# Splitting the attention exponentials between the Scalar engine and a polynomial on the Vector engine, with reordered probability-times-V products and shared SBUF scratch

A Trainium2 kernel in raw Bass, reviewed for correctness before it was run.

## The reference

~~~python
import numpy as np
import jax
import jax.numpy as jnp
def _softmax(x, axis=-1):
    return jax.nn.softmax(x, axis=axis)
def _gelu(x):
    return jax.nn.gelu(x, approximate=True)
def _silu(x):
    return jax.nn.silu(x)
def _sigmoid(x):
    return jax.nn.sigmoid(x)
def _layernorm(x, axis=-1, eps=1e-05):
    m = jnp.mean(x, axis=axis, keepdims=True)
    v = jnp.var(x, axis=axis, keepdims=True)
    return (x - m) / jnp.sqrt(v + eps)
def _scatter_add(tgt, idx, src, axis=0):
    return tgt.at[idx].add(src)
def _segment_sum(src, seg, n):
    return jax.ops.segment_sum(src, seg, n)
kernel_name = 'mk_seq_postln_d1_jaxref_r8_83fcb6'
def setup_inputs(seed: int=0):
    np.random.seed(seed)
    _w = jnp.asarray
    def _L0_attn_setup():
        import jax, jax.numpy as jnp
        import numpy as np
        HIDDEN = 256
        HEADS = 16
        HEAD_DIM = HIDDEN // HEADS
        B, S = (2, 256)
        key = jax.random.key(seed)
        ks = jax.random.split(key, 9)
        scale = 1.0 / np.sqrt(HIDDEN)
        inp = {'X': jax.random.normal(ks[0], (B, S, HIDDEN), dtype=jnp.float32), 'Wq': jax.random.normal(ks[1], (HIDDEN, HIDDEN), dtype=jnp.float32) * scale, 'bq': jax.random.normal(ks[2], (HIDDEN,), dtype=jnp.float32) * 0.01, 'Wk': jax.random.normal(ks[3], (HIDDEN, HIDDEN), dtype=jnp.float32) * scale, 'bk': jax.random.normal(ks[4], (HIDDEN,), dtype=jnp.float32) * 0.01, 'Wv': jax.random.normal(ks[5], (HIDDEN, HIDDEN), dtype=jnp.float32) * scale, 'bv': jax.random.normal(ks[6], (HIDDEN,), dtype=jnp.float32) * 0.01, 'Wo': jax.random.normal(ks[7], (HIDDEN, HIDDEN), dtype=jnp.float32) * scale, 'bo': jax.random.normal(ks[8], (HIDDEN,), dtype=jnp.float32) * 0.01}
        return inp
    _L0_attn_in = _L0_attn_setup()
    def _L0_ffn_setup():
        import jax, jax.numpy as jnp
        import numpy as np
        HIDDEN = 256
        INTER = 1024
        B, S = (4, 128)
        def _qmatmul(x, w_int8, scale):
            y = jnp.einsum('bsh,ho->bso', x, w_int8.astype(x.dtype))
            return y * scale
        key = jax.random.key(seed)
        ks = jax.random.split(key, 7)
        x = jax.random.normal(ks[0], (B, S, HIDDEN), dtype=jnp.float32)
        w_gate = jax.random.randint(ks[1], (HIDDEN, INTER), -128, 128, dtype=jnp.int32).astype(jnp.int8)
        w_up = jax.random.randint(ks[2], (HIDDEN, INTER), -128, 128, dtype=jnp.int32).astype(jnp.int8)
        w_down = jax.random.randint(ks[3], (INTER, HIDDEN), -128, 128, dtype=jnp.int32).astype(jnp.int8)
        s_gate = jax.random.uniform(ks[4], (INTER,), dtype=jnp.float32) * 0.02 + 0.001
        s_up = jax.random.uniform(ks[5], (INTER,), dtype=jnp.float32) * 0.02 + 0.001
        s_down = jax.random.uniform(ks[6], (HIDDEN,), dtype=jnp.float32) * 0.02 + 0.001
        return {'x': x, 'w_gate': w_gate, 'w_up': w_up, 'w_down': w_down, 's_gate': s_gate, 's_up': s_up, 's_down': s_down}
    _L0_ffn_in = _L0_ffn_setup()
    _d = {'L0_attn_X': _L0_attn_in['X'], 'L0_attn_Wq': _L0_attn_in['Wq'], 'L0_attn_bq': _L0_attn_in['bq'], 'L0_attn_Wk': _L0_attn_in['Wk'], 'L0_attn_bk': _L0_attn_in['bk'], 'L0_attn_Wv': _L0_attn_in['Wv'], 'L0_attn_bv': _L0_attn_in['bv'], 'L0_attn_Wo': _L0_attn_in['Wo'], 'L0_attn_bo': _L0_attn_in['bo'], 'L0_ffn_w_gate': _L0_ffn_in['w_gate'], 'L0_ffn_w_up': _L0_ffn_in['w_up'], 'L0_ffn_w_down': _L0_ffn_in['w_down'], 'L0_ffn_s_gate': _L0_ffn_in['s_gate'], 'L0_ffn_s_up': _L0_ffn_in['s_up'], 'L0_ffn_s_down': _L0_ffn_in['s_down']}
    _x0 = _d['L0_attn_X']
    _d['L0_attn_X'] = jax.random.normal(jax.random.fold_in(jax.random.key(seed), 1), (1, 2048, 256), dtype=_x0.dtype)
    del _x0
    return _d
def reference(L0_attn_X, L0_attn_Wq, L0_attn_bq, L0_attn_Wk, L0_attn_bk, L0_attn_Wv, L0_attn_bv, L0_attn_Wo, L0_attn_bo, L0_ffn_w_gate, L0_ffn_w_up, L0_ffn_w_down, L0_ffn_s_gate, L0_ffn_s_up, L0_ffn_s_down):
    def _L0_attn_ref(X, Wq, bq, Wk, bk, Wv, bv, Wo, bo):
        import jax, jax.numpy as jnp
        import numpy as np
        HIDDEN = 256
        HEADS = 16
        HEAD_DIM = HIDDEN // HEADS
        B, S = (2, 256)
        b, s, _ = X.shape
        Q = X @ Wq + bq
        K = X @ Wk + bk
        V = X @ Wv + bv
        q = Q.reshape(b, s, HEADS, HEAD_DIM).transpose(0, 2, 1, 3)
        k = K.reshape(b, s, HEADS, HEAD_DIM).transpose(0, 2, 1, 3)
        v = V.reshape(b, s, HEADS, HEAD_DIM).transpose(0, 2, 1, 3)
        scores = jnp.einsum('bhqd,bhkd->bhqk', q, k) / np.sqrt(HEAD_DIM)
        attn = jax.nn.softmax(scores, axis=-1)
        out = jnp.einsum('bhqk,bhkd->bhqd', attn, v)
        out = out.transpose(0, 3, 2, 1).reshape(b, s, HEADS * HEAD_DIM)
        return out @ Wo + bo
    def _L0_ffn_ref(x, w_gate, w_up, w_down, s_gate, s_up, s_down):
        import jax, jax.numpy as jnp
        import numpy as np
        HIDDEN = 256
        INTER = 1024
        B, S = (4, 128)
        def _qmatmul(x, w_int8, scale):
            y = jnp.einsum('bsh,ho->bso', x, w_int8.astype(x.dtype))
            return y * scale
        gate = jax.nn.silu(_qmatmul(x, w_gate, s_gate))
        up = _qmatmul(x, w_up, s_up)
        fuse = gate * up
        return _qmatmul(fuse, w_down, s_down)
    x = L0_attn_X
    x = _layernorm(x + _L0_attn_ref(x, L0_attn_Wq, L0_attn_bq, L0_attn_Wk, L0_attn_bk, L0_attn_Wv, L0_attn_bv, L0_attn_Wo, L0_attn_bo), axis=-1)
    x = _layernorm(x + _L0_ffn_ref(x, L0_ffn_w_gate, L0_ffn_w_up, L0_ffn_w_down, L0_ffn_s_gate, L0_ffn_s_up, L0_ffn_s_down), axis=-1)
    return x
_drawn_inputs = setup_inputs
def setup_inputs(seed=0):
    import zlib
    import numpy as np
    out = dict(_drawn_inputs(seed))
    spreads = {}
    factors = {'L0_attn_bq': 55.313, 'L0_attn_bk': 64.0, 'L0_attn_bv': 3.789, 'L0_attn_bo': 4.056}
    for name, (base, spread) in spreads.items():
        noise = np.random.default_rng([zlib.crc32(name.encode()), seed]).standard_normal(out[name].shape)
        drawn = base * np.exp(spread * noise) if base else spread * noise
        out[name] = jnp.asarray(drawn.astype(out[name].dtype))
    for name, factor in factors.items():
        out[name] = (out[name] * factor).astype(out[name].dtype)
    return out
~~~

## The kernel before

This version passed the check below.

Parts that the change does not touch are left out, as marked.

~~~python
import numpy as np
import concourse.bass as bass
from concourse import mybir
from contextlib import ExitStack
def layer_program(nc, X, Wq, bq, Wk, bk, Wv, bv, Wo, bo, w_gate, w_up, w_down, s_gate, s_up, s_down, out):
    f32, f32r, bf16 = mybir.dt.float32, mybir.dt.float32r, mybir.dt.bfloat16
    i8, i32 = mybir.dt.int8, mybir.dt.int32
    ALU = mybir.AluOpType
    ACT = mybir.ActivationFunctionType
    AXX = mybir.AxisListType.X
    MAX_ACROSS = bass.bass_isa.ReduceOp.max
    P = 128
    S, HID = X.shape[1], X.shape[2]
    NH = 16
    HD = HID // NH
    INTER = s_gate.shape[0]
    KO = HID // P
    TT = S // P
    CW = 512
    CH = S // CW
    TPC = TT // CH
    MT = INTER // P
    HPB = P // HD
    NQ = 4
    QUADS = NH // NQ
    STEPS = CH * QUADS
    UPS = TT
    UW = CW // HD
    SHIFT_ROWS = 2
    PROD = 1 + SHIFT_ROWS
    ROWS = PROD + 3 * HD
    HALF = 64
    VW = HD + 1
    NSLOT = 2
    SCALE = float(HD) ** -0.5
    SAFE = 40.0
    EPS = 1e-5
    with ExitStack() as ctx:
        arena_at = (nc.sbuf_base + 63) // 64 * 64
        place_at = [arena_at]
        def place(name, shape, dt, at=None):
            size = int(np.prod(shape[1:])) * {f32: 4, f32r: 4, i32: 4, bf16: 2, i8: 1}[dt]
            where = place_at[0] if at is None else at
            if at is None:
                place_at[0] += (size + 63) // 64 * 64
            return nc.alloc_sbuf_tensor_at(name, shape, dt, offset=where)
        def region(size):
            at = place_at[0]
            place_at[0] += size
            return at
        KB = 1024
        x_tok = place("x_tok", [P, TT, HID], f32)
        gate8 = place("gate8", [P, KO, INTER // 4], i32)
        up8 = place("up8", [P, KO, INTER // 4], i32)
        down8 = place("down8", [P, MT, HID // 4], i32)
# ... lines 56 to 70 left out
        bound_neg = place("bound_neg", [P, 1], f32)
        exact_flag = place("exact_flag", [P, 1], i32)
        row_max = place("row_max", [P, STEPS, NQ * TPC], f32)
        shift = place("shift", [HALF, SHIFT_ROWS, CW], f32r)
        shift_rest = place("shift_rest", [HALF, CW], f32)
        den = place("den", [P, KO, UW], f32)
        stats = place("stats", [P, TT, 6], f32)
        mean_var = place("mean_var", [P, TT, 2], f32)
        var_eps = place("var_eps", [P, TPC], f32)
        rstd = place("rstd", [P, TT], f32)
        neg_mean = place("neg_mean", [P, TT], f32)
        warm = place("warm", [P, TPC], f32)
        minus_half = place("minus_half", [P, TPC], f32)
        at = place_at[0]
        v_all = place("v_all", [P, TT, NH, VW], f32)
        w_raw = place("w_raw", [P, 3, KO * HID], f32, at)
        x_by = x_tok[:].rearrange("p (j c) n -> p j c n", c=CH)
        at_parts = region(32 * KB)
        k_part = [place(f"k_part{i}", [P, 2, S], f32r, at_parts + 16 * KB * i) for i in range(KO)]
        wd = place("wd", [P, MT, HID], f32r, at_parts + 16 * KB)
        r_tmp = place("r_tmp", [P, TPC, HID], f32, at_parts + 24 * KB)
        out_tmp = place("out_tmp", [P, TPC, HID], f32, at_parts + 28 * KB)
        at = region(32 * KB)
        qy = place("qy", [P, CH, KO, 2, CW], f32r, at)
        at = region(48 * KB)
        k_stack = [place(f"k_stack{i}", [P, 2, S], f32r, at + 16 * KB * i) for i in range(QUADS - 1)]
        k_stack.append(place("k_stack3", [P, 2, S], f32r, at_parts))
        squares = place("squares", [P, 4, S], bf16, at + 16 * KB)
        w_hi = place("w_hi", [P, 3, KO, HID], f32r, at + 32 * KB)
        w_lo = place("w_lo", [P, 3, KO, HID], f32r, at + 38 * KB)
        wg = place("wg", [P, KO, INTER], f32r, at)
        wu = place("wu", [P, KO, INTER], f32r, at + 8 * KB)
        h_hi = place("h_hi", [P, MT, CW], f32r, at + 16 * KB)
        h_lo = place("h_lo", [P, MT, CW], f32r, at + 32 * KB)
        at = region(8 * KB)
        q_slot = [place(f"q_slot{i}", [P, 2, CW], f32r, at + 4 * KB * i) for i in range(NSLOT)]
        h32 = place("h32", [P, 2, CW], f32, at)
        sg = place("sg", [P, 2, CW], f32, at + 4 * KB)
        at = region(33 * KB)
        probs = place("probs", [P, 3, NQ, CW], f32, at)
        at32 = place("at32", [P, KO, VW, UW], f32, at + 24 * KB)
        attn_q = [place(f"attn_q{i}", [P, HD, UW], f32, at + 29 * KB + 2 * KB * i) for i in range(2)]
        xt_hi = place("xt_hi", [P, KO, S], f32r, at)
        xt_lo = place("xt_lo", [P, KO, S], f32r, at + 16 * KB)
        at_dram = nc.dram_tensor("at_dram", [CH, HD, NH, VW, UW], f32).ap()
        ps = ctx.enter_context(nc.psum_tensor("ps", [P, 8, CW], f32))
        ACC = 6
        def sem(name):
            return ctx.enter_context(nc.semaphore(name))
        x_loaded = [sem(f"x_loaded{c}") for c in range(CH)]
        w_loaded = [sem(f"w_loaded{i}") for i in range(4)]
        bias_loaded = sem("bias_loaded")
        bv_loaded = sem("bv_loaded")
# ... lines 124 to 153 left out
        gen_turned = sem("gen_turned")
        gen_split = sem("gen_split")
        gen_reloaded = sem("gen_reloaded")
        bound_ready = sem("bound_ready")
        bound_zero = sem("bound_zero")
        k_loaded = [sem(f"k_loaded{i}") for i in range(QUADS)]
        q_loaded = [sem(f"q_loaded{i}") for i in range(NSLOT)]
        scores_ready = sem("scores_ready")
        exp_done = sem("exp_done")
        pv_done = sem("pv_done")
        attn_saved = sem("attn_saved")
        at_put = [sem(f"at_put{i}") for i in range(2)]
        at_moved = sem("at_moved")
        den_ready = sem("den_ready")
        attn_scaled = sem("attn_scaled")
        ffn_w_ready = sem("ffn_w_ready")
        bo_added = sem("bo_added")
        wo_psum = sem("wo_psum")
        ln1_sum = sem("ln1_sum")
# ... lines 173 to 200 left out
        FFN_BANK = 7
        SCALE_AT, WO_AT, TURN_AT = 7, 10, 13
        LAST = CH - 1
        QK = [(c, k) for c in range(CH) for k in (0, 2, 1, 3)]
        NQK = len(QK)
        QK_BANKS = 4
        X_BANK = 6
        WARM_BANK, WARM_BEFORE, WARM_BEHIND = 5, 24, 8
        V_BANK = [4, 5, 2, 3, 4, 5, 7, 6]
        NORM_BANK = [6, 7, 0, 1]
        LAST_SQUARES = NQK - 4
        QUERY = 16 * 2 * NQ
        SHIFT = 16 * NQ
        def loaded(s):
            return QUERY + (s // 2) * (QUERY + SHIFT)
        def keys_of(quad):
            return 16 * 2 * NQ * 2 if quad == 0 else 16 * (2 * NQ + 2)
        def part_of(c, k, part):
            if k < 2:
                return qy[:, c, k, part, :]
            return k_part[k - 2][:, part, c * CW:(c + 1) * CW]
        @block.sync
        def _(sp):
            def load_weight(i, w):
                sp.dma_start(w_raw[:, i, :].rearrange("p (k n) -> p k n", k=KO),
                             w.rearrange("(k p) n -> p k n", p=P)).then_inc(w_loaded[i], 16)
            def load_x(j):
                for d in range(CH):
# ... lines 229 to 238 left out
            sp.dma_start(bo_b[:], bo.partition_broadcast(P)).then_inc(bo_loaded, 16)
            sp.dma_start(wo[:], Wo.rearrange("(k p) n -> p k n", p=P)).then_inc(w_loaded[3], 16)
            sp.dma_start(sdown_b[:], s_down.partition_broadcast(P)).then_inc(scales_loaded, 16)
            sp.dma_start(sgate_c[:], s_gate.rearrange("(k p) -> p k", p=P),
# ... lines 243 to 247 left out
            sp.dma_start(down8[:], w_down.rearrange("(k p) n -> p k n", p=P)).then_inc(late_loaded, 16)
            def load_q(s, slot, hh, done):
                h, base, c = NQ * (s % QUADS) + hh, HALF * (hh % 2) + PROD, s // QUADS
                row, ko = HD * (h % HPB), h // HPB
# ... lines 252 to 255 left out
                sp.dma_start(dst[base + 2 * HD:base + 3 * HD, hh // 2, :],
                             src[row:row + HD, c, ko, 1, :]).then_inc(done, 16)
            def load_k(quad, hh, first=0, last=S):
                h, base = NQ * quad + hh, HALF * (hh % 2) + PROD
                row, ko = HD * (h % HPB), h // HPB
                dst, src = k_stack[quad].bitcast(f32), k_part[ko].bitcast(f32)
                sp.dma_start(dst[base:base + 2 * HD, hh // 2, first:last],
                             src[row:row + HD, 0:2, first:last]).then_inc(k_loaded[quad], 16)
                sp.dma_start(dst[base + 2 * HD:base + 3 * HD, hh // 2, first:last],
                             src[row:row + HD, 0, first:last]).then_inc(k_loaded[quad], 16)
            def load_keys(quad):
                ones = k_stack[0].bitcast(f32)
                for half in range(2):
                    at = HALF * half
                    sp.dma_start(k_stack[quad].bitcast(f32)[at:at + PROD, :, :], ones[at:at + PROD, :, :]
                                 ).then_inc(k_loaded[quad], 16)
                for hh in range(NQ):
                    load_k(quad, hh)
# ... lines 274 to 281 left out
            def move_out(s):
                c = s // QUADS
                for hh in range(NQ):
                    sp.dma_start(at_dram[c, :, NQ * (s % QUADS) + hh, :, :].rearrange("r d u -> d r u"),
                                 attn_q[s % 2][32 * hh:32 * hh + VW, :, :]).then_inc(at_put[s % 2], 16)
            def move_in(c):
                for i in range(2):
                    sp.wait_ge(at_put[i], 16 * NQ * (QUADS // 2) * (c + 1))
                if c:
                    sp.wait_ge(wo_psum, 2 * c)
# ... lines 292 to 307 left out
            load_keys(1)
            sp.wait_ge(v_psum, TT // 2)
            load_keys(2)
            for quad in range(2):
                sp.wait_ge(k_loaded[quad], keys_of(quad))
            load_keys(3)
            sp.wait_ge(flag_ready, 1)
            need_exact = sp.value_load(exact_flag[0:1, 0:1], min_val=0, max_val=1)
            with sp.If(need_exact > 0):
                sp.wait_ge(q_loaded[0], QUERY)
                for s in range(STEPS):
                    if s:
                        sp.wait_ge(gen_max, s * NQ * TPC + 2)
                    load_queries(s, 0, gen_loaded)
                sp.wait_ge(gen_max, STEPS * NQ * TPC + 2)
                load_queries(0, 0, gen_reloaded)
                sp.wait_ge(gen_split, 3)
# ... lines 325 to 327 left out
            for s in range(STEPS):
                if s + NSLOT < STEPS:
                    sp.wait_ge(scores_ready, 2 * UPS * (s + 1))
                    load_queries(s + NSLOT, s % NSLOT, q_loaded[s % NSLOT])
                    load_shift(s + NSLOT, s % NSLOT, q_loaded[s % NSLOT])
# ... lines 333 to 348 left out
        def _(pool):
            steps = [0]
            def then(instruction):
                steps[0] += 1
                instruction.then_inc(pool_step, 1)
                pool.wait_ge(pool_step, steps[0])
            then(nc.gpsimd.memset(ident[:], 0.0))
            nc.gpsimd.affine_select(out=ident[:], in_=ident[:], compare_op=ALU.not_equal, fill=1.0, base=0,
# ... lines 357 to 362 left out
            nc.gpsimd.memset(minus_half[:], -0.5).then_inc(warm_ready, 1)
            pool.wait_ge(warm_ready, 1)
            for half in range(2):
                nc.gpsimd.memset(k_stack[0].bitcast(f32)[HALF * half:HALF * half + PROD, :, :], 1.0
                                 ).then_inc(ones_ready, 1)
                pool.wait_ge(ones_ready, half + 1)
            pool.wait_ge(w_ready, 3)
            nc.gpsimd.memset(v_all[:, :, :, HD:VW], 1.0).then_inc(v_ones, 1)
            for n in range(LAST_SQUARES):
                c, k = QK[n]
                part = part_of(c, k, 0).bitcast(f32)
                pool.wait_ge(hi_ready, n + 1)
                nc.gpsimd.tensor_tensor(squares[:, k, c * CW:(c + 1) * CW], part, part, ALU.mult
                                        ).then_inc(squares_pool, 1)
            pool.wait_ge(norms_ready, 3)
            nc.gpsimd.partition_all_reduce(norm_all[:], norm_qk[:], P, MAX_ACROSS).then_inc(norms_reduced, 1)
            pool.wait_ge(bo_loaded, 16)
            pool.wait_ge(xt_ready, 2 * CH)
            for t in range(0, TT, 2):
                nc.gpsimd.tensor_tensor(x_tok[:, t:t + 2, :], x_tok[:, t:t + 2, :],
                                        bo_b[:].unsqueeze(1).to_broadcast([P, 2, HID]), ALU.add
                                        ).then_inc(bo_added, 1)
            def ln1_power(c):
                pool.wait_ge(ln1_var, c + 1)
                nc.gpsimd.tensor_tensor(rstd[:, TPC * c:TPC * (c + 1)], var_eps[:], minus_half[:], ALU.pow
                                        ).then_inc(ln1_rstd, 1)
            pool.wait_ge(late_loaded, 16 * 3)
            for c in range(LAST):
                ln1_power(c)
            pool.wait_ge(scores_ready, 2 * UPS * (STEPS - QUADS + 1))
            nc.gpsimd.tensor_copy(wg[:], gate8[:].bitcast(i8)).then_inc(ffn_w_ready, 1)
            nc.gpsimd.tensor_copy(wu[:], up8[:].bitcast(i8)).then_inc(ffn_w_ready, 1)
            for quad in range(2, QUADS):
                pool.wait_ge(k_loaded[quad], keys_of(quad))
            nc.gpsimd.tensor_copy(wd[:], down8[:].bitcast(i8)).then_inc(ffn_w_ready, 1)
            ln1_power(LAST)
            for c in range(LAST):
                pool.wait_ge(ln2_var, c + 1)
                nc.gpsimd.tensor_tensor(rstd[:, 0:TPC], var_eps[:], minus_half[:], ALU.pow).then_inc(ln2_rstd, 1)
            pool.wait_ge(down_free, 2 * LAST + 1)
            nc.gpsimd.tensor_tensor(r_tmp[:, 0:2, :], r_tmp[:, 0:2, :], x_by[:, 0:2, LAST, :], ALU.add
                                    ).then_inc(tail_sum, 1)
            for b in range(2):
                pool.wait_ge(ln2_var, LAST + b + 1)
                nc.gpsimd.tensor_tensor(rstd[:, 2 * b:2 * b + 2], var_eps[:, 2 * b:2 * b + 2],
                                        minus_half[:, 0:2], ALU.pow).then_inc(ln2_rstd, 1)
        @block.scalar
        def _(act):
            for d in range(2, CH):
                act.dma_start(x_tok[UW * d:UW * (d + 1), 0:TPC, :], x_view[0, d]).then_inc(x_loaded[0], 16)
            act.dma_start(w_raw[:, 0, :].rearrange("p (k n) -> p k n", k=KO),
                          Wq.rearrange("(k p) n -> p k n", p=P)).then_inc(w_loaded[0], 16)
            act.dma_start(bq_c[:], bq.rearrange("(k p) -> p k", p=P),
                          allow_slow_non_contiguous=True).then_inc(bias_loaded, 16)
            act.dma_start(bk_c[:], bk.rearrange("(k p) -> p k", p=P),
                          allow_slow_non_contiguous=True).then_inc(bias_loaded, 16)
            act.wait_ge(warm_ready, 1)
            nc.scalar.activation(warm[:], minus_half[:], ACT.Exp).then_inc(warm_ready, 1)
            def hi_of_w(i):
                act.wait_ge(w_loaded[i], 16)
                nc.scalar.copy(w_hi[:, i, :, :], w_raw[:, i, :].rearrange("p (k n) -> p k n", k=KO)
                               ).then_inc(w_hi_ready, 1)
            def hi_of_x(c):
                for ko in range(KO):
                    t = KO * c + ko
                    act.wait_ge(xt_psum, t + 1)
                    nc.scalar.copy(xt_hi[:, ko, c * CW:(c + 1) * CW], ps[:, X_BANK + ko, :]
                                   ).then_inc(xt_hi_ready, 1)
# ... lines 431 to 433 left out
            hi_of_w(2)
            for n, (c, k) in enumerate(QK):
                b_c = bq_c if k < 2 else bk_c
                if n == 0:
                    act.wait_ge(bias_loaded, 16 * 2)
                act.wait_ge(proj_psum, n + 1)
                nc.scalar.activation(part_of(c, k, 0), ps[:, n % QK_BANKS, :], ACT.Identity,
                                     bias=b_c[:, k % 2:k % 2 + 1]).then_inc(hi_ready, 1)
                if n >= LAST_SQUARES:
                    act.wait_ge(hi_ready, n + 1)
                    nc.scalar.activation(squares[:, k, c * CW:(c + 1) * CW], part_of(c, k, 0).bitcast(f32), ACT.Square
                                         ).then_inc(squares_act, 1)
                if n % 4 == 1 and c + 1 < CH:
                    hi_of_x(c + 1)
            act.wait_ge(v_psum, TT // 2)
            for g in range(2 * UPS * STEPS):
                u, p = g // 2, g % 2
                ring = g % 3
                act.wait_ge(scores_ready, g + 1)
                if p == 0 and u >= 3:
                    act.wait_ge(pv_done, u - 2)
                nc.scalar.activation(
                    probs[:, u % 3, 2 * p:2 * p + 2, :].rearrange("p a b -> p (a b)"),
                    ps[:, 2 * ring:2 * ring + 2, :].rearrange("p a b -> p (a b)"),
                    ACT.Exp, bias=0.0, scale=SCALE).then_inc(exp_done, 1)
            act.wait_ge(warm_ready, 2)
            nc.scalar.activation(warm[:], minus_half[:], ACT.Silu)
            act.wait_ge(scales_loaded, 16 * 3)
            def h_high(u):
                act.wait_ge(gate_up_free, u + 1)
                nc.scalar.copy(h_hi[:, u % MT, :], h32[:, u % 2, :]).then_inc(h_hi_ready, 1)
            for u in range(CH * MT):
                act.wait_ge(gate_up_psum, u + 1)
                if u >= 2:
                    act.wait_ge(gate_up_free, u - 1)
                nc.scalar.activation(sg[:, u % 2, :], ps[:, u % 2, :], ACT.Silu, scale=sgate_c[:, u % MT:u % MT + 1]
                                     ).then_inc(silu_done, 1)
                if u % MT:
                    h_high(u - 1)
                if u % MT == MT - 1:
                    h_high(u)
            act.wait_ge(stored, 16 * CH * LAST)
            for b in range(2):
                i = 2 * b
                act.wait_ge(tail_mean, b + 1)
                nc.scalar.activation(out_tmp[:, i, :], r_tmp[:, i, :], ACT.Identity, scale=rstd[:, i:i + 1],
                                     bias=neg_mean[:, i:i + 1]).then_inc(tail_scaled, 1)
                act.wait_ge(ln2_ready, LAST + b + 1)
                act.wait_ge(tail_scaled, b + 1)
                for d in range(2, CH):
                    act.dma_start(out_view[LAST, d, :, i:i + 2, :], out_tmp[UW * d:UW * (d + 1), i:i + 2, :]
                                  ).then_inc(stored, 16)
        @block.vector
        def _(dve):
            steps = [0]
            def then(instruction):
                steps[0] += 1
                instruction.then_inc(dve_step, 1)
                dve.wait_ge(dve_step, steps[0])
            nc.vector.memset(shift[:].bitcast(i32), 0).then_inc(zero_ready, 1)
            for slot in range(NSLOT):
                for half in range(2):
                    nc.vector.memset(q_slot[slot][HALF * half:HALF * half + PROD, :, :].bitcast(i32), 0
                                     ).then_inc(zero_ready, 1)
            def lo_of_w(i):
                dve.wait_ge(w_hi_ready, i + 1)
                nc.vector.tensor_tensor(w_lo[:, i, :, :], w_raw[:, i, :].rearrange("p (k n) -> p k n", k=KO),
                                        w_hi[:, i, :, :].bitcast(f32), ALU.subtract).then_inc(w_ready, 1)
            def lo_of_x(c):
                for ko in range(KO):
                    dve.wait_ge(xt_hi_ready, KO * c + ko + 1)
                    nc.vector.tensor_tensor(xt_lo[:, ko, c * CW:(c + 1) * CW], ps[:, X_BANK + ko, :],
                                            xt_hi[:, ko, c * CW:(c + 1) * CW].bitcast(f32), ALU.subtract
                                            ).then_inc(xt_ready, 1)
            lo_of_w(0)
# ... lines 509 to 523 left out
            dve.wait_ge(norms_ready, 2)
            nc.vector.tensor_tensor(norm_qk[:], norm_max[:, 0:2], norm_max[:, 2:4], ALU.max).then_inc(norms_ready, 1)
            def save_v(p):
                dve.wait_ge(v_psum, p + 1)
                nc.vector.tensor_tensor(
                    v_all[:, 2 * p:2 * p + 2, :, 0:HD],
                    ps[:, V_BANK[p], :].rearrange("p (t h d) -> p t h d", t=2, d=HD),
                    bv_b[:].rearrange("p (h d) -> p h d", d=HD).unsqueeze(1).to_broadcast([P, 2, NH, HD]),
                    ALU.add).then_inc(v_ready, 1)
            dve.wait_ge(bv_loaded, 16)
            for p in range(3):
                save_v(p)
            dve.wait_ge(norms_reduced, 1)
            then(nc.vector.tensor_tensor(norm_sum[:], norm_all[:, 0:1], norm_all[:, 1:2], ALU.add))
            nc.vector.tensor_scalar(bound_neg[:], norm_sum[:], -0.51, None, ALU.mult).then_inc(norms_ready, 1)
            then(nc.vector.tensor_scalar(norm_ok[:], norm_sum[:], 0.51 * SCALE, SAFE, ALU.mult, ALU.is_le))
            nc.vector.tensor_scalar(exact_flag[:], norm_ok[:], -1.0, 1.0, ALU.mult, ALU.add).then_inc(flag_ready, 1)
            def write_bound(slot):
                for half in range(2):
                    row = q_slot[slot][HALF * half:HALF * half + 1, :, :]
                    nc.vector.tensor_scalar(row, row.bitcast(f32), bound_neg[HALF * half:HALF * half + 1, 0:1], None,
                                            ALU.add).then_inc(bound_ready, 1)
            dve.wait_ge(zero_ready, 1 + 2 * NSLOT)
            dve.wait_ge(norms_ready, 4)
# ... lines 548 to 553 left out
            with dve.If(need_exact > 0):
# ... lines 555 to 560 left out
                with dve.Fori(0, STEPS) as s:
                    for i in range(NQ * TPC):
                        dve.wait_ge(gen_scores, s * NQ * TPC + i + 1)
                        nc.vector.reduce_max(row_max[:, bass.ds(s, 1), i], ps[:, 4 * (i % 2):4 * (i % 2) + 4, :]
                                             .rearrange("p a b -> p (a b)"), AXX).then_inc(gen_max, 1)
                dve.wait_ge(gen_turned, TPC)
                turned = ps[0:HALF, 0, :]
                nc.vector.tensor_scalar(shift[:, 0, :], turned, -1.0, None, ALU.mult).then_inc(gen_split, 1)
                dve.wait_ge(gen_split, 1)
                nc.vector.scalar_tensor_tensor(shift_rest[:], turned, -1.0, shift[:, 0, :].bitcast(f32), ALU.mult,
                                               ALU.subtract).then_inc(gen_split, 1)
                dve.wait_ge(gen_split, 2)
                nc.vector.tensor_copy(shift[:, 1, :], shift_rest[:]).then_inc(gen_split, 1)
            def save_attn(s):
                dve.wait_ge(pv_done, UPS * (s + 1))
                if s >= 2:
                    dve.wait_ge(at_put[s % 2], 16 * NQ * (s // 2))
                nc.vector.tensor_copy(attn_q[s % 2][:], ps[:, ACC, :].rearrange("p (u r) -> p r u", r=HD)
                                      ).then_inc(attn_saved, 1)
# ... lines 580 to 604 left out
            def ln1_scale(c):
                dve.wait_ge(ln1_rstd, c + 1)
                for j in range(TPC):
                    t = TPC * c + j
                    nc.vector.tensor_scalar(x_by[:, j, c, :], x_by[:, j, c, :], mean_var[:, t, 0:1], rstd[:, t:t + 1],
                                            ALU.subtract, ALU.mult).then_inc(ln1_ready, 1)
            def ln1_parts(c, ko):
                bank = FFN_BANK if c < LAST else 6 + ko
                dve.wait_ge(yt_psum, KO * c + ko + 1)
                nc.vector.tensor_copy(qy[:, c, ko, 0, :], ps[:, bank, :]).then_inc(yt_hi_ready, 1)
                dve.wait_ge(yt_hi_ready, KO * c + ko + 1)
                nc.vector.tensor_tensor(qy[:, c, ko, 1, :], ps[:, bank, :], qy[:, c, ko, 0, :].bitcast(f32), ALU.subtract
                                        ).then_inc(yt_ready, 1)
            dve.wait_ge(bo_added, TT // 2)
            for s in range(STEPS):
                save_attn(s)
                c = s // QUADS - 1
                if s >= QUADS and s % QUADS == 0:
                    scale_attn(c)
                    ln1_add(c, 0)
                    ln1_add(c, 1)
                    ln1_stats(c)
                    ln1_scale(c)
                if s >= QUADS and s % QUADS == 1:
                    ln1_parts(c, 0)
                    ln1_parts(c, 1)
            dve.wait_ge(scales_loaded, 16 * 3)
            def ln2_step(c, step):
                if step == 0:
                    for b in range(2):
                        dve.wait_ge(down_psum, c * TPC + 2 * b + 2)
                        nc.vector.tensor_tensor(r_tmp[:, 2 * b:2 * b + 2, :], ps[:, 4 + 2 * b:6 + 2 * b, 0:HID],
                                                sdown_b[:].unsqueeze(1).to_broadcast([P, 2, HID]), ALU.mult
                                                ).then_inc(down_free, 1)
                elif step == 1:
                    dve.wait_ge(down_free, 2 * c + 2)
                    nc.vector.tensor_tensor(r_tmp[:], r_tmp[:], x_by[:, :, c, :], ALU.add).then_inc(ln2_sum, 1)
                elif step == 2:
                    dve.wait_ge(ln2_sum, c + 1)
                    for i in range(TPC):
# ... lines 645 to 666 left out
            for c in range(CH):
                for m in range(MT):
# ... lines 669 to 674 left out
                    nc.vector.scalar_tensor_tensor(h32[:, u % 2, :], ps[:, 2 + u % 2, :], sup_c[:, m:m + 1],
                                                   sg[:, u % 2, :], ALU.mult, ALU.mult).then_inc(gate_up_free, 1)
                    if m:
                        h_low(u - 1)
# ... lines 679 to 696 left out
            def tail_stats(b):
# ... lines 698 to 705 left out
                nc.vector.tensor_scalar(var_eps[:, 2 * b:2 * b + 2], mean_var[:, 2 * b:2 * b + 2, 1], EPS, None,
                                        ALU.add).then_inc(ln2_var, 1)
            tail_scale_down(0)
            tail_scale_down(1)
# ... lines 710 to 717 left out
            for b in range(2):
                i = 2 * b
                dve.wait_ge(ln2_rstd, LAST + b + 1)
                nc.vector.scalar_tensor_tensor(neg_mean[:, i:i + 1], mean_var[:, i, 0:1], -1.0, rstd[:, i:i + 1],
                                               ALU.mult, ALU.mult).then_inc(tail_mean, 1)
                nc.vector.tensor_scalar(out_tmp[:, i + 1, :], r_tmp[:, i + 1, :], mean_var[:, i + 1, 0:1],
                                        rstd[:, i + 1:i + 2], ALU.subtract, ALU.mult).then_inc(ln2_ready, 1)
        @block.tensor
        def _(pe):
# ... lines 727 to 802 left out
            with pe.If(need_exact > 0):
# ... lines 804 to 806 left out
                for quad in range(QUADS):
                    pe.wait_ge(k_loaded[quad], keys_of(quad))
                pe.wait_ge(v_ready, TT // 2)
                pe.wait_ge(norms_ready, 2)
                with pe.Fori(0, CH) as c:
                    for quad in range(QUADS):
                        pe.wait_ge(gen_loaded, (c * QUADS + quad + 1) * QUERY)
                        for i in range(NQ * TPC):
                            hh, t = i // TPC, i % TPC
                            base, p = HALF * (hh % 2), hh // 2
                            pe.wait_ge(gen_max, (c * QUADS + quad) * NQ * TPC + i + 1)
                            for b in range(CH):
                                last = nc.tensor.matmul(ps[:, 4 * (i % 2) + b, :],
# ... lines 820 to 822 left out
                            last.then_inc(gen_scores, 1)
                pe.wait_ge(gen_max, STEPS * NQ * TPC + 2)
                for t in range(TPC):
                    nc.tensor.transpose(ps[0:HALF, 0, t * P:(t + 1) * P],
# ... lines 827 to 830 left out
            def scores(g):
                u, p = g // 2, g % 2
                s, kt, ring = u // UPS, u % UPS, g % 3
                slot = s % NSLOT
                if kt == 0 and p == 0:
                    pe.wait_ge(q_loaded[slot], loaded(s))
                    if s < QUADS:
                        pe.wait_ge(k_loaded[s], keys_of(s))
                    if s == 0:
                        pe.wait_ge(ones_ready, 2)
                    if s < NSLOT:
                        pe.wait_ge(bound_ready, 2 * (s + 1))
                if g == 0:
                    pe.wait_ge(norms_ready, 2)
                elif g < 3:
                    pe.wait_ge(v_ready, 2 * (g + 1))
                else:
                    pe.wait_ge(exp_done, g - 2)
                for half in range(2):
                    base = HALF * half
                    last = nc.tensor.matmul(ps[:, 2 * ring + half, :],
                                            k_stack[s % QUADS][base:base + ROWS, p, kt * P:(kt + 1) * P],
                                            q_slot[slot][base:base + ROWS, p, :], start=True, stop=True)
                last.then_inc(scores_ready, 1)
            def prob_times_v(u):
                s, kt = u // UPS, u % UPS
                if u == 0:
                    pe.wait_ge(v_ones, 1)
                    pe.wait_ge(v_ready, TT // 2)
                elif kt == 0:
                    pe.wait_ge(attn_saved, s)
                pe.wait_ge(exp_done, 2 * (u + 1))
                for hh in range(NQ):
                    last = nc.tensor.matmul(ps[32 * hh:32 * hh + VW, ACC, :],
                                            v_all[:, kt, NQ * (s % QUADS) + hh, :],
                                            probs[:, u % 3, hh, :], start=(kt == 0), stop=(kt == TT - 1))
                last.then_inc(pv_done, 1)
            def project_out(c, b):
                bank = FFN_BANK if c < LAST else 6 + b
                if b == 0:
                    pe.wait_ge(attn_scaled, c + 1)
                if c == 0 and b == 0:
                    pe.wait_ge(w_loaded[3], 16)
                if b == 0 and c == LAST:
                    pe.wait_ge(down_free, 2)
                if b == 0 and c:
                    pe.wait_ge(yt_ready, KO * c)
                if b == 1 and c < LAST:
                    pe.wait_ge(ln1_sum, 2 * c + 1)
                for half in range(2):
# ... lines 881 to 885 left out
                last.then_inc(wo_psum, 1)
            def turn_y(c, ko):
                bank = FFN_BANK if c < LAST else 6 + ko
                if ko == 0:
# ... lines 890 to 896 left out
            UNITS = UPS * STEPS
            for u in range(UNITS):
                scores(2 * u)
                scores(2 * u + 1)
                if u >= 2:
                    prob_times_v(u - 2)
                s, kt = u // UPS, u % UPS
                c = s // QUADS - 1
                if c >= 0 and s % QUADS == 1 and kt in (4, 7):
                    project_out(c, kt // 7)
                if c >= 0 and s % QUADS == 2 and kt in (4, 7):
                    turn_y(c, kt // 7)
            prob_times_v(UNITS - 2)
            prob_times_v(UNITS - 1)
            pe.wait_ge(ffn_w_ready, 3)
            def down(u):
                c, m = u // MT, u % MT
                pe.wait_ge(h_ready, u + 1)
                if u == 0:
                    pe.wait_ge(attn_saved, STEPS)
                if m == 0 and c == 1:
                    pe.wait_ge(yt_ready, KO * CH)
                if m == 0 and c >= 2:
                    pe.wait_ge(down_free, 2 * c)
                for i in range(TPC):
                    for j, h in enumerate((h_hi, h_lo)):
                        last = nc.tensor.matmul(ps[:, 4 + i, 0:HID], h[:, m, i * P:(i + 1) * P], wd[:, m, :],
                                                start=(m == 0 and j == 0), stop=(m == MT - 1 and j == 1))
                    if m == MT - 1:
                        last.then_inc(down_psum, 1)
# ... lines 927 to 947 left out
_INS = ['L0_attn_X', 'L0_attn_Wq', 'L0_attn_bq', 'L0_attn_Wk', 'L0_attn_bk', 'L0_attn_Wv', 'L0_attn_bv', 'L0_attn_Wo',
        'L0_attn_bo', 'L0_ffn_w_gate', 'L0_ffn_w_up', 'L0_ffn_w_down', 'L0_ffn_s_gate', 'L0_ffn_s_up', 'L0_ffn_s_down']
def kernel(**inputs):
# ... lines 951 to 954 left out
    for name in _INS:
# ... lines 956 to 959 left out
        args.append(nc.dram_tensor(f"in_{name}", a.shape, mybir.dt.from_np(a.dtype), kind="ExternalInput").ap())
    shape = np.shape(inputs['L0_attn_X'])
    args.append(nc.dram_tensor("out_0", shape, mybir.dt.float32, kind="ExternalOutput").ap())
# ... lines 963 to 966 left out
~~~

## The change

The change takes load off the Scalar engine by computing some score tiles' exponentials on the Vector engine. A scaled conversion to int32 splits the exponent from the fraction, and a monic degree-5 polynomial supplies the power of two. The Scalar engine adds a log bias so that both paths carry the same factor, which cancels in the softmax. The probability-times-V order is permuted so that a polynomial tile is consumed several units after its scores. The FFN also starts once the gate and up weights are ready, without waiting for the down weights.

~~~diff
--- before.py
+++ after.py
@@ -1,4 +1,5 @@
+import math
 import numpy as np
 import concourse.bass as bass
 from concourse import mybir
 from contextlib import ExitStack
@@ -31,11 +32,19 @@
     ROWS = PROD + 3 * HD
     HALF = 64
     VW = HD + 1
     NSLOT = 2
+    HALVES = 6
     SCALE = float(HD) ** -0.5
     SAFE = 40.0
     EPS = 1e-5
+    POLY = [0.4982859140894164613, 0.35375531691484622205, 0.10783493581371737526, 0.038644725022105762576,
+            -0.0003985434765180381617, 0.0018775767000199889862]
+    MONIC = [p / POLY[5] for p in POLY[:5]]
+    EXP_FACTOR = 2.0 / POLY[5]
+    TO_BITS = SCALE * math.log2(math.e) * 2 ** 23
+    LOWEST = -126.0 * 2 ** 23
+    FRACTION, ONE, EXPONENT, BIAS = 0x007FFFFF, 0x3F800000, 0x7F800000, 0x40000000
     with ExitStack() as ctx:
         arena_at = (nc.sbuf_base + 63) // 64 * 64
         place_at = [arena_at]
         def place(name, shape, dt, at=None):
@@ -79,8 +88,9 @@
         var_eps = place("var_eps", [P, TPC], f32)
         rstd = place("rstd", [P, TT], f32)
         neg_mean = place("neg_mean", [P, TT], f32)
         warm = place("warm", [P, TPC], f32)
+        log_factor = place("log_factor", [P, 1], f32)
         minus_half = place("minus_half", [P, TPC], f32)
         at = place_at[0]
         v_all = place("v_all", [P, TT, NH, VW], f32)
         w_raw = place("w_raw", [P, 3, KO * HID], f32, at)
@@ -89,8 +99,11 @@
         k_part = [place(f"k_part{i}", [P, 2, S], f32r, at_parts + 16 * KB * i) for i in range(KO)]
         wd = place("wd", [P, MT, HID], f32r, at_parts + 16 * KB)
         r_tmp = place("r_tmp", [P, TPC, HID], f32, at_parts + 24 * KB)
         out_tmp = place("out_tmp", [P, TPC, HID], f32, at_parts + 28 * KB)
+        bits = place("bits", [P, 2, CW], i32, at_parts + 16 * KB)
+        mant = place("mant", [P, 2, CW], i32, at_parts + 20 * KB)
+        poly = [place(f"poly{i}", [P, 2, CW], f32, at_parts + 24 * KB + 4 * KB * i) for i in range(2)]
         at = region(32 * KB)
         qy = place("qy", [P, CH, KO, 2, CW], f32r, at)
         at = region(48 * KB)
         k_stack = [place(f"k_stack{i}", [P, 2, S], f32r, at + 16 * KB * i) for i in range(QUADS - 1)]
@@ -106,9 +119,9 @@
         q_slot = [place(f"q_slot{i}", [P, 2, CW], f32r, at + 4 * KB * i) for i in range(NSLOT)]
         h32 = place("h32", [P, 2, CW], f32, at)
         sg = place("sg", [P, 2, CW], f32, at + 4 * KB)
         at = region(33 * KB)
-        probs = place("probs", [P, 3, NQ, CW], f32, at)
+        probs = place("probs", [P, HALVES, 2, CW], f32, at)
         at32 = place("at32", [P, KO, VW, UW], f32, at + 24 * KB)
         attn_q = [place(f"attn_q{i}", [P, HD, UW], f32, at + 29 * KB + 2 * KB * i) for i in range(2)]
         xt_hi = place("xt_hi", [P, KO, S], f32r, at)
         xt_lo = place("xt_lo", [P, KO, S], f32r, at + 16 * KB)
@@ -159,8 +172,14 @@
         k_loaded = [sem(f"k_loaded{i}") for i in range(QUADS)]
         q_loaded = [sem(f"q_loaded{i}") for i in range(NSLOT)]
         scores_ready = sem("scores_ready")
         exp_done = sem("exp_done")
+        factor_ready = sem("factor_ready")
+        poly_read = sem("poly_read")
+        poly_bits = sem("poly_bits")
+        poly_exponent = sem("poly_exponent")
+        poly_step = sem("poly_step")
+        poly_done = sem("poly_done")
         pv_done = sem("pv_done")
         attn_saved = sem("attn_saved")
         at_put = [sem(f"at_put{i}") for i in range(2)]
         at_moved = sem("at_moved")
@@ -214,8 +233,29 @@
         def loaded(s):
             return QUERY + (s // 2) * (QUERY + SHIFT)
         def keys_of(quad):
             return 16 * 2 * NQ * 2 if quad == 0 else 16 * (2 * NQ + 2)
+        def poly_tiles(s):
+            if s < 2:
+                return []
+            if s > QUADS and s % QUADS == 1:
+                return [10]
+            if s > QUADS and s % QUADS == 2:
+                return [4, 10]
+            return [2, 7, 12]
+        def value_order(s):
+            behind = {2: 6, 4: 8, 7: 11, 10: 15, 12: 15}
+            late = {behind[kt]: kt for kt in poly_tiles(s)}
+            others = [kt for kt in range(UPS) if kt not in poly_tiles(s)]
+            return [late[i] if i in late else others.pop(0) for i in range(UPS)]
+        ORDER = [value_order(s) for s in range(STEPS)]
+        BY_POLY = [2 * (UPS * s + kt) for s in range(STEPS) for kt in poly_tiles(s)]
+        POLY_NO = {g: n for n, g in enumerate(BY_POLY)}
+        BY_ACT = [g for g in range(2 * UPS * STEPS) if g not in POLY_NO]
+        ACT_NO = {g: n for n, g in enumerate(BY_ACT)}
+        def products_of(g):
+            s, kt = g // 2 // UPS, g // 2 % UPS
+            return UPS * s + (kt if g % 2 else ORDER[s].index(kt)) + 1
         def part_of(c, k, part):
             if k < 2:
                 return qy[:, c, k, part, :]
             return k_part[k - 2][:, part, c * CW:(c + 1) * CW]
@@ -391,10 +431,9 @@
                 ln1_power(c)
             pool.wait_ge(scores_ready, 2 * UPS * (STEPS - QUADS + 1))
             nc.gpsimd.tensor_copy(wg[:], gate8[:].bitcast(i8)).then_inc(ffn_w_ready, 1)
             nc.gpsimd.tensor_copy(wu[:], up8[:].bitcast(i8)).then_inc(ffn_w_ready, 1)
-            for quad in range(2, QUADS):
-                pool.wait_ge(k_loaded[quad], keys_of(quad))
+            pool.wait_ge(poly_done, len(BY_POLY))
             nc.gpsimd.tensor_copy(wd[:], down8[:].bitcast(i8)).then_inc(ffn_w_ready, 1)
             ln1_power(LAST)
             for c in range(LAST):
                 pool.wait_ge(ln2_var, c + 1)
@@ -407,12 +446,12 @@
                 nc.gpsimd.tensor_tensor(rstd[:, 2 * b:2 * b + 2], var_eps[:, 2 * b:2 * b + 2],
                                         minus_half[:, 0:2], ALU.pow).then_inc(ln2_rstd, 1)
         @block.scalar
         def _(act):
+            act.dma_start(w_raw[:, 0, :].rearrange("p (k n) -> p k n", k=KO),
+                          Wq.rearrange("(k p) n -> p k n", p=P)).then_inc(w_loaded[0], 16)
             for d in range(2, CH):
                 act.dma_start(x_tok[UW * d:UW * (d + 1), 0:TPC, :], x_view[0, d]).then_inc(x_loaded[0], 16)
-            act.dma_start(w_raw[:, 0, :].rearrange("p (k n) -> p k n", k=KO),
-                          Wq.rearrange("(k p) n -> p k n", p=P)).then_inc(w_loaded[0], 16)
             act.dma_start(bq_c[:], bq.rearrange("(k p) -> p k", p=P),
                           allow_slow_non_contiguous=True).then_inc(bias_loaded, 16)
             act.dma_start(bk_c[:], bk.rearrange("(k p) -> p k", p=P),
                           allow_slow_non_contiguous=True).then_inc(bias_loaded, 16)
@@ -445,18 +484,20 @@
                                          ).then_inc(squares_act, 1)
                 if n % 4 == 1 and c + 1 < CH:
                     hi_of_x(c + 1)
             act.wait_ge(v_psum, TT // 2)
-            for g in range(2 * UPS * STEPS):
-                u, p = g // 2, g % 2
+            act.wait_ge(factor_ready, 1)
+            waited = 0
+            for n, g in enumerate(BY_ACT):
                 ring = g % 3
                 act.wait_ge(scores_ready, g + 1)
-                if p == 0 and u >= 3:
-                    act.wait_ge(pv_done, u - 2)
+                if n >= HALVES and products_of(BY_ACT[n - HALVES]) > waited:
+                    waited = products_of(BY_ACT[n - HALVES])
+                    act.wait_ge(pv_done, waited)
                 nc.scalar.activation(
-                    probs[:, u % 3, 2 * p:2 * p + 2, :].rearrange("p a b -> p (a b)"),
+                    probs[:, n % HALVES, :, :].rearrange("p a b -> p (a b)"),
                     ps[:, 2 * ring:2 * ring + 2, :].rearrange("p a b -> p (a b)"),
-                    ACT.Exp, bias=0.0, scale=SCALE).then_inc(exp_done, 1)
+                    ACT.Exp, bias=log_factor[:], scale=SCALE).then_inc(exp_done, 1)
             act.wait_ge(warm_ready, 2)
             nc.scalar.activation(warm[:], minus_half[:], ACT.Silu)
             act.wait_ge(scales_loaded, 16 * 3)
             def h_high(u):
@@ -489,8 +530,9 @@
             def then(instruction):
                 steps[0] += 1
                 instruction.then_inc(dve_step, 1)
                 dve.wait_ge(dve_step, steps[0])
+            nc.vector.memset(log_factor[:], math.log(EXP_FACTOR)).then_inc(factor_ready, 1)
             nc.vector.memset(shift[:].bitcast(i32), 0).then_inc(zero_ready, 1)
             for slot in range(NSLOT):
                 for half in range(2):
                     nc.vector.memset(q_slot[slot][HALF * half:HALF * half + PROD, :, :].bitcast(i32), 0
@@ -614,21 +656,56 @@
                 nc.vector.tensor_copy(qy[:, c, ko, 0, :], ps[:, bank, :]).then_inc(yt_hi_ready, 1)
                 dve.wait_ge(yt_hi_ready, KO * c + ko + 1)
                 nc.vector.tensor_tensor(qy[:, c, ko, 1, :], ps[:, bank, :], qy[:, c, ko, 0, :].bitcast(f32), ALU.subtract
                                         ).then_inc(yt_ready, 1)
+            def exponentials(n):
+                g = BY_POLY[n]
+                ring, res = g % 3, poly[n % 2]
+                mant_f, bits_f = mant.bitcast(f32), bits.bitcast(f32)
+                if n == 0:
+                    for quad in range(2, QUADS):
+                        dve.wait_ge(k_loaded[quad], keys_of(quad))
+                dve.wait_ge(scores_ready, g + 1)
+                nc.vector.tensor_scalar(bits[:], ps[:, 2 * ring:2 * ring + 2, :], TO_BITS, LOWEST, ALU.mult, ALU.max
+                                        ).then_inc(poly_read, 1)
+                dve.wait_ge(poly_read, n + 1)
+                nc.vector.tensor_scalar(mant[:], bits[:], FRACTION, ONE, ALU.bitwise_and, ALU.bitwise_or
+                                        ).then_inc(poly_bits, 1)
+                dve.wait_ge(poly_bits, n + 1)
+                nc.vector.tensor_scalar(bits[:], bits[:], EXPONENT, BIAS, ALU.bitwise_and, ALU.bitwise_xor
+                                        ).then_inc(poly_exponent, 1)
+                if n >= 2:
+                    dve.wait_ge(pv_done, products_of(BY_POLY[n - 2]))
+                nc.vector.scalar_tensor_tensor(res[:], mant_f[:], MONIC[4], mant_f[:], ALU.add, ALU.mult
+                                               ).then_inc(poly_step, 1)
+                for i in (3, 2, 1):
+                    dve.wait_ge(poly_step, 4 * n + 4 - i)
+                    nc.vector.scalar_tensor_tensor(res[:], res[:], MONIC[i], mant_f[:], ALU.add, ALU.mult
+                                                   ).then_inc(poly_step, 1)
+                dve.wait_ge(poly_exponent, n + 1)
+                dve.wait_ge(poly_step, 4 * n + 4)
+                nc.vector.scalar_tensor_tensor(res[:], res[:], MONIC[0], bits_f[:], ALU.add, ALU.mult
+                                               ).then_inc(poly_done, 1)
             dve.wait_ge(bo_added, TT // 2)
             for s in range(STEPS):
-                save_attn(s)
                 c = s // QUADS - 1
-                if s >= QUADS and s % QUADS == 0:
+                if s:
+                    save_attn(s - 1)
+                norm = c >= 0 and s % QUADS == 1
+                parts = c >= 0 and s % QUADS == 2
+                if norm:
                     scale_attn(c)
                     ln1_add(c, 0)
                     ln1_add(c, 1)
                     ln1_stats(c)
                     ln1_scale(c)
-                if s >= QUADS and s % QUADS == 1:
+                if parts:
                     ln1_parts(c, 0)
-                    ln1_parts(c, 1)
+                for i, kt in enumerate(poly_tiles(s)):
+                    exponentials(POLY_NO[2 * (UPS * s + kt)])
+                    if parts and i == 0:
+                        ln1_parts(c, 1)
+            save_attn(STEPS - 1)
             dve.wait_ge(scales_loaded, 16 * 3)
             def ln2_step(c, step):
                 if step == 0:
                     for b in range(2):
@@ -843,10 +920,12 @@
                 if g == 0:
                     pe.wait_ge(norms_ready, 2)
                 elif g < 3:
                     pe.wait_ge(v_ready, 2 * (g + 1))
+                elif g - 3 in POLY_NO:
+                    pe.wait_ge(poly_read, POLY_NO[g - 3] + 1)
                 else:
-                    pe.wait_ge(exp_done, g - 2)
+                    pe.wait_ge(exp_done, ACT_NO[g - 3] + 1)
                 for half in range(2):
                     base = HALF * half
                     last = nc.tensor.matmul(ps[:, 2 * ring + half, :],
                                             k_stack[s % QUADS][base:base + ROWS, p, kt * P:(kt + 1) * P],
@@ -858,13 +937,22 @@
                     pe.wait_ge(v_ones, 1)
                     pe.wait_ge(v_ready, TT // 2)
                 elif kt == 0:
                     pe.wait_ge(attn_saved, s)
-                pe.wait_ge(exp_done, 2 * (u + 1))
+                tiles = [ORDER[s][kt], kt]
+                pairs = [2 * (UPS * s + tiles[p]) + p for p in range(2)]
+                pe.wait_ge(exp_done, 1 + max(ACT_NO[g] for g in pairs if g in ACT_NO))
+                if pairs[0] in POLY_NO:
+                    pe.wait_ge(poly_done, POLY_NO[pairs[0]] + 1)
                 for hh in range(NQ):
+                    g = pairs[hh // 2]
+                    if g in POLY_NO:
+                        prob = poly[POLY_NO[g] % 2][:, hh % 2, :]
+                    else:
+                        prob = probs[:, ACT_NO[g] % HALVES, hh % 2, :]
                     last = nc.tensor.matmul(ps[32 * hh:32 * hh + VW, ACC, :],
-                                            v_all[:, kt, NQ * (s % QUADS) + hh, :],
-                                            probs[:, u % 3, hh, :], start=(kt == 0), stop=(kt == TT - 1))
+                                            v_all[:, tiles[hh // 2], NQ * (s % QUADS) + hh, :],
+                                            prob, start=(kt == 0), stop=(kt == TT - 1))
                 last.then_inc(pv_done, 1)
             def project_out(c, b):
                 bank = FFN_BANK if c < LAST else 6 + b
                 if b == 0:
@@ -903,17 +991,18 @@
                 s, kt = u // UPS, u % UPS
                 c = s // QUADS - 1
                 if c >= 0 and s % QUADS == 1 and kt in (4, 7):
                     project_out(c, kt // 7)
-                if c >= 0 and s % QUADS == 2 and kt in (4, 7):
-                    turn_y(c, kt // 7)
+                if c >= 0 and s % QUADS == 2 and kt in (1, 6):
+                    turn_y(c, kt // 6)
             prob_times_v(UNITS - 2)
             prob_times_v(UNITS - 1)
-            pe.wait_ge(ffn_w_ready, 3)
+            pe.wait_ge(ffn_w_ready, 2)
             def down(u):
                 c, m = u // MT, u % MT
                 pe.wait_ge(h_ready, u + 1)
                 if u == 0:
+                    pe.wait_ge(ffn_w_ready, 3)
                     pe.wait_ge(attn_saved, STEPS)
                 if m == 0 and c == 1:
                     pe.wait_ge(yt_ready, KO * CH)
                 if m == 0 and c >= 2:
~~~

## The check

The check is the build for the chip, then a run in the instruction-level simulator with its race detector on. The run must end, and the outputs must be finite and agree with the reference within bounds. The ways it can end:

A. it passes
B. a data race: two accesses to the same memory (SBUF, PSUM or DRAM) that nothing orders, a PSUM bank conflict among them
C. a semaphore race: a wait that different increments can meet, or an increment or clear that is not ordered with a wait and can change what the wait sees
D. deadlock or hang: instructions wait on each other for ever, whether the build finds the cycle, the simulator stops, or the run times out
E. NaN or inf turns up in an output or on the way
F. wrong values: finite, but they differ from the reference by more than the check allows
G. a read of memory that was never written or still holds another tile's data, or an access out of bounds
H. the build refuses the kernel: no space, an operand or instruction that the hardware rules do not allow, or a check of the builder such as low-precision accumulation
I. the chip stops the program with an error

## The review, before the run

**Arithmetic.** `POLY` sums to 1.0000 at m=1 and to 2.0000 at m=2, so it approximates 2^(m-1). The five `scalar_tensor_tensor` steps are Horner's rule on the monic form. `bits & EXPONENT ^ BIAS` gives exponent field n+128, which is 2^(n+1), so `EXP_FACTOR = 2.0 / POLY[5]` is the right common factor. With `SAFE = 40` the shifted arguments lie in about [-80, 0], so n ≥ -116 and neither the clamp nor an inf is reached. Rounding in the int conversion costs about 1e-6 relative. All four masks are exact in fp32, and in and out are int32.

**Scratch overlay.** `bits`, `mant` and `poly` occupy bytes 16–32 KB of `at_parts`, which are `k_part[1]`, then `wd`, `r_tmp` and `out_tmp`.
- The last DMA reads of `k_part[1]` are quads 2 and 3. The first call waits `k_loaded[quad], keys_of(quad)`, the full 160 each.
- Pool writes `wd` after `poly_done, len(BY_POLY)`, which is 33. The last reads of `bits` and `mant` precede that increment.
- `r_tmp` and `out_tmp` are written after `save_attn(STEPS - 1)`, which waits for all 256 `pv_done`, so PE has finished with `poly`.

**Score ring.** `scores(g)` waits for the reader of g-3 through `poly_read` or `exp_done` at `ACT_NO[g - 3] + 1`. Three two-bank rings keep PE, ACT and DVE on different banks. Before the FFN reuses banks 0–5, PE has waited for the ACT exponential of g=511 and for every `poly_done`.

**Product order.** For [2,7,12] the order is 0,1,3,4,5,6,2,8,9,10,11,7,13,14,15,12. ACT tiles run at most one early. Products lag scores by two units, so their scores are already issued. `products_of` matches this order. For each hh the start and stop flags still fall on the first and last product, and the four heads are in separate quadrants.

**Buffer reuse.** ACT slot n%6 waits for the product of `BY_ACT[n - 6]`, unit u-3 at the latest, which PE issues in iteration u-1, before scores of unit u. `poly[n % 2]` waits for `products_of(BY_POLY[n - 2])`; after step 2, tile 7 waits for the previous step's last polynomial tile (12 or 10), consumed at kt=1.

**Deadlock.** Tile kt blocks PE at unit kt+1, p=1.
- `save_attn(s-1)` needs the product issued at kt=1, before tile 2 blocks at kt=3.
- In norm steps the projections are at kt 4 and 7, before tile 10 blocks at kt=11.
- In parts steps the turns are at kt 1 and 6. `ln1_parts(c, 0)` precedes tile 4, and `ln1_parts(c, 1)` follows it.
- No cycle appears. The sequence of `save_attn` and LN1 calls on DVE is otherwise unchanged.

**Semaphores.** `poly_step` reaches 4n+1 to 4n+4, and the waits `4 * n + 4 - i` match. Each new semaphore is incremented by DVE alone. `ffn_w_ready` is waited at 2 before gate/up and at 3 before `wd` is read.

**Space.** `log_factor` adds 64 bytes to an arena of roughly 206 KB, by estimate because some placements are not shown.

**Least trusted place.** `bits` is single-buffered. The final op of tile n reads `bits_f`, and tile n+1 begins with a write of `bits[:]`. Only `scores_ready` is waited in between, and for tile 2 then tile 7 that does not imply `poly_done`. Only DVE program order covers this write-after-read. The Trainium skill's page "VectorE: DVE Perf Modes" says the next op does not start until the pipe empties, and its stale cases are read-after-write. Every read-after-write here has a wait: `poly_read`, `poly_bits`, `poly_step`, `poly_exponent`. So the order should hold on the engine, and a detector that follows it would accept it. A stricter one would report a race.

The second doubt is how integer immediates of bitwise ops are encoded. Representable masks make a wrong value unlikely.

Chances: A 61%, B 16%, C 1%, D 6%, E 1%, F 7%, G 2%, H 5%, I 1%.

Forecast: A

## The result

The version failed with a data race.

~~~text
RaceCondition: Single-core race (core 0)
WRITE(bits_89) without proper synchronization with prior op READ(bits_89) which is DVE instruction #62, but this WRITE is only synchronized with DVE instructions through #61.
Prior Instruction I-2555 : DVE TensorScalarPtr wait:S[poly_step]>=4 out=[dt.float32@poly0_91_set:[[1024, 128], [1, 1024]]] in=[dt.float32@poly0_91_set:[[1024, 128], [1, 1024]], 265.38778100735465, dt.float32@bits_89_set:[[1024, 128], [1, 1024]]] op0=AluOpType.add reverse0=False op1=AluOpType.mult reverse1=False apply_transpose=False is_tensor_scalar_addr=False is_scalar_tensor_tensor=True is_tensor_tensor_scan=False negate_second_output=False  update:S[poly_done]++1
Current Instruction I-2557 : DVE TensorScalarPtr wait:S[scores_ready]>=79 out=[dt.int32@bits_89_set:[[1024, 128], [1, 1024]]] in=[dt.float32@ps_set:[[4096, 128], [1, 1024]], 3025550.7903903713, -1056964608] op0=AluOpType.mult reverse0=False op1=AluOpType.max reverse1=False apply_transpose=False is_tensor_scalar_addr=False is_scalar_tensor_tensor=False is_tensor_tensor_scan=False negate_second_output=False  update:S[poly_read]++1
~~~

## The repair

A later version passed the same check. Against the failing version:

~~~diff
--- before.py
+++ after.py
@@ -658,18 +658,20 @@
                 nc.vector.tensor_tensor(qy[:, c, ko, 1, :], ps[:, bank, :], qy[:, c, ko, 0, :].bitcast(f32), ALU.subtract
                                         ).then_inc(yt_ready, 1)
             def exponentials(n):
                 g = BY_POLY[n]
                 ring, res = g % 3, poly[n % 2]
                 mant_f, bits_f = mant.bitcast(f32), bits.bitcast(f32)
                 if n == 0:
                     for quad in range(2, QUADS):
                         dve.wait_ge(k_loaded[quad], keys_of(quad))
+                if n:
+                    dve.wait_ge(poly_done, n)
                 dve.wait_ge(scores_ready, g + 1)
                 nc.vector.tensor_scalar(bits[:], ps[:, 2 * ring:2 * ring + 2, :], TO_BITS, LOWEST, ALU.mult, ALU.max
                                         ).then_inc(poly_read, 1)
                 dve.wait_ge(poly_read, n + 1)
                 nc.vector.tensor_scalar(mant[:], bits[:], FRACTION, ONE, ALU.bitwise_and, ALU.bitwise_or
                                         ).then_inc(poly_bits, 1)
                 dve.wait_ge(poly_bits, n + 1)
                 nc.vector.tensor_scalar(bits[:], bits[:], EXPONENT, BIAS, ALU.bitwise_and, ALU.bitwise_xor
                                         ).then_inc(poly_exponent, 1)
~~~

## Why

**The fault.** `bits` is one buffer for all 33 polynomial tiles. The last op of a tile reads it:

`nc.vector.scalar_tensor_tensor(res[:], res[:], MONIC[0], bits_f[:], ALU.add, ALU.mult`

The first op of the next tile overwrites it:

`nc.vector.tensor_scalar(bits[:], ps[:, 2 * ring:2 * ring + 2, :], TO_BITS, LOWEST, ALU.mult, ALU.max`

Between neighbouring tiles of a `[2, 7, 12]` step the only wait between the two is `dve.wait_ge(scores_ready, g + 1)`. Both ops run on the Vector engine, and no wait on `poly_done` separates them.

**Which trip.** The write waits `scores_ready>=79`, so g = 78. `BY_POLY` begins at s = 2 with 2·(32+2) = 68 and then 2·(32+7) = 78, so the write is tile n = 1 (s = 2, kt = 7). The read waits `poly_step>=4`, which is 4n + 4 for n = 0. Its immediate 265.39 is `MONIC[0]`, and it writes `poly0`.

**Why `scores_ready` does not help.**
- PE issues `scores(78)` in unit 39.
- Its earlier waits on tile 0 reach only `poly_read` ≥ 1, taken by `scores(71)` because g - 3 = 68. That increment comes from the tile's first op.
- PE waits for `poly_done` of tile 0 only at the product with index 6 of the step. That is `prob_times_v(38)`, issued in unit 40, after `scores(78)`.

So `scores_ready` ≥ 79 can hold before tile 0's last op is known to be finished.

**Why through #61.** The engine's latest evidence is the wait `poly_step>=4`, met by the last of the four Horner steps that come before the final op. Counting back one from DVE #62 makes that step #61. The final op announces its end only on `poly_done`, which DVE never awaits here. In s = 2, `norm` and `parts` are both false, so no other op or wait lies between the two tiles.

**How far it reaches.** By the code, every step with tiles `[2, 7, 12]` has two such bare pairs. Eight steps have that list, which gives 16 pairs. Across step boundaries `save_attn` waits for `pv_done`, whose products followed `poly_done`. In the `[4, 10]` steps `ln1_parts(c, 1)` waits on a later DVE op. The tool reports only the first pair, so the count of 16 is read from the code.

`mant` is safe without a new wait, because all its readers are covered by the `poly_step` waits.

**The repair.** The only change is `if n:` with `dve.wait_ge(poly_done, n)` before the first op. `poly_done` is incremented once per tile, only by the final op. Value n therefore means that tile n-1 has finished reading `bits`.

This is a real order on the exact pair reported, not a way round the checker. It cannot deadlock, because the increment comes from an earlier op of the same queue. No line of the repair is unrelated. The later version passed the whole check, so that check found no further race, and the polynomial's values and the semaphore counts were accepted there too.

**Not settled.** Nothing shows whether the failing version would have produced wrong numbers had the detector been off.

## On a chip

Harm is unlikely but not excluded, and no chip run is shown. The Trainium skill's page "VectorE: DVE Perf Modes" measures stale data for same-engine read-after-write, while this is write-after-read on an in-order queue, where the later op's results should trail the earlier op's reads. The same page says that the drain is no data-visibility fence and that an op which is not held starts earlier, so it gives no guarantee for leaving the wait out.

## The review in hindsight

The review found the exact pair. It named `bits` as single-buffered, saw that `scores_ready` does not imply `poly_done` for tile 2 then tile 7, and called it the least trusted place. It then chose A on this step: "So the order should hold on the engine, and a detector that follows it would accept it."

Two things were assumed there. The first is that the detector credits program order on one engine. The passing kernel hinted otherwise. It places `act.wait_ge(warm_ready, 2)` before ACT's second write of `warm`, which no shown line reads. The value 2 is reached by ACT's own first write of `warm`, so in the lines shown the wait serves only to order one engine against itself. The new code too waits on every read-after-write inside a tile, and what is bare is the reuse of `bits` between neighbouring tiles of a `[2, 7, 12]` step.

The second is the use of the skill page. The review cited the sentence that the next op does not start until the pipe empties. It left out that the same passage denies a data-visibility fence and says an op that is not held starts earlier.

With the missing order proved from the code, B deserved the larger chance, not 16%. The arithmetic, the overlay, the product order and the deadlock analysis are consistent with the later passing run.

## What to carry to other kernels

When a scratch buffer is reused on every trip by one engine, find the last reader of the old trip and the first writer of the new one, and look for a wait or an explicit drain that covers that reader's completion. Program order on the Vector engine did not satisfy this race detector for this write-after-read. A wait on another engine's semaphore does not help when that engine had waited for no more than an earlier op of the same tile. Adding waits for every read-after-write inside a trip need not cover the step from one trip to the next.
